# A change to a kernel

A Trainium2 kernel in Tile for eight cores. Each change is traced through the code before it is run; then its result is given, and at the end why.

## The inputs

From the reference program:

~~~python
kernel_name = 'mk_metaformer_d1_conv_nhwc256_r2_0e5ce5'
~~~

The reference program's inputs, by name, type and shape, before any split over the cores:

~~~text
x: bfloat16 [1, 192, 192, 128]
L0_conv_l_pair: bfloat16 [1, 192, 192, 128]
L0_conv_protein_pair: bfloat16 [1, 192, 192, 128]
L0_conv_inter_pair: bfloat16 [1, 192, 192, 128]
L0_conv_z_mask: bfloat16 [1, 192, 192]
L0_conv_ln_g: bfloat16 [128]
L0_conv_ln_b: bfloat16 [128]
L0_conv_lnc_g: bfloat16 [64]
L0_conv_lnc_b: bfloat16 [64]
L0_conv_Wg1: bfloat16 [128, 64]
L0_conv_bg1: bfloat16 [64]
L0_conv_Wg2: bfloat16 [128, 64]
L0_conv_bg2: bfloat16 [64]
L0_conv_Wg3: bfloat16 [128, 64]
L0_conv_bg3: bfloat16 [64]
L0_conv_W1: bfloat16 [128, 64]
L0_conv_b1: bfloat16 [64]
L0_conv_W2: bfloat16 [128, 64]
L0_conv_b2: bfloat16 [64]
L0_conv_W3: bfloat16 [128, 64]
L0_conv_b3: bfloat16 [64]
L0_conv_Wend: bfloat16 [128, 128]
L0_conv_bend: bfloat16 [128]
L0_conv_Wsum: bfloat16 [64, 128]
L0_conv_bsum: bfloat16 [128]
L0_ffn_Wr: bfloat16 [128, 8]
L0_ffn_br: bfloat16 [8]
L0_ffn_W1: bfloat16 [8, 128, 256]
L0_ffn_b1: bfloat16 [8, 256]
L0_ffn_W2: bfloat16 [8, 256, 128]
L0_ffn_b2: bfloat16 [8, 128]
L0_ffn_gamma: bfloat16 [128]
L0_ffn_beta: bfloat16 [128]
~~~

## The kernel

This version passes the check below. Parts that the changes do not touch are left out, as marked.

~~~python
import concourse.bass as bass
import concourse.tile as tile
from concourse import mybir
from concourse.libnrt import PhysicalAddress, logical_to_physical_core_id
from concourse.kernels.custom_comms.operand import get_peer_info
from concourse.masks import make_identity
A = mybir.ActivationFunctionType
ALU = mybir.AluOpType
AX = mybir.AxisListType
BF = mybir.dt.bfloat16
F32 = mybir.dt.float32
I32 = mybir.dt.int32
RG = [list(range(8))]
MAGIC = float(0x5F3759DF)
NTOK = 192 * 192
CAP = 5760.0
def input_shard_spec():
    s = ("core_a", "core_b", "hbm")
    return {
        "x": (None, s, None, None),
        "L0_conv_inter_pair": (None, s, None, None),
        "L0_conv_z_mask": (None, s, None),
        "L0_conv_l_pair": (None, None, s, None),
        "L0_conv_protein_pair": (None, None, s, None),
    }
def kernel(tc, ins, outs):
    nc = tc.nc
    V, S, P, T, SP = nc.vector, nc.scalar, nc.gpsimd, nc.tensor, nc.sync
# ... lines 29 to 33 left out
    ):
        wk = tc.sbuf_pool(name="work", bufs=2)
        wk_cm, wk = wk, wk.__enter__()
        sm_cm = tc.psum_pool(name="small", bufs=1)
        smp = sm_cm.__enter__()
        class _Tr:
            tile = staticmethod(lambda sh, dt, name, tag: smp.tile(sh, dt, name=name, tag=tag, bufs=2 if tag == "tr" else 1))
        class _St:
            tile = staticmethod(lambda sh, dt, name, tag: smp.tile(sh, dt, name=name, tag="st", bufs=1))
        trp, stp = _Tr, _St
        def mm(n=128, name="mm"):
            return mmp.tile([128, 2, 512], F32, name=name, tag="mm")
        ident = cst.tile([128, 128], BF, name="ident")
        make_identity(nc, ident[:])
        xv = ins["x"][:, :, :, :].rearrange("b r s c -> (b r s) c")
        ipv = ins["L0_conv_inter_pair"][:, :, :, :].rearrange("b r s c -> (b r s) c")
        ppv = ins["L0_conv_protein_pair"][:, :, :, :].rearrange("b i k c -> (b i) k c")
        lpv = ins["L0_conv_l_pair"][:, :, :, :].rearrange("b i k c -> (b i) k c")
        def load_row(v, u, nm):
            t = wk.tile([128, 2, 6, 128], BF, name=nm, tag="nat", bufs=4)
            SP.dma_start(
                out=t[:], in_=v[1536 * u:1536 * u + 1536, :].rearrange("(h p a) c -> p h a c", h=2, p=128)
            )
            return t
        def load_col(v, u, nm, perm):
            t = wk.tile([96, 2, 8, 128], BF, name=nm, tag="nat", bufs=4)
            if perm:
                for hi in range(2):
                    SP.dma_start(out=t[:, hi], in_=v[:, 8 * u:8 * u + 8, :].rearrange(
                        "(a h b) k c -> h a b k c", h=2, b=4)[hi])
                return t
            SP.dma_start(out=t[:], in_=v[:, 8 * u:8 * u + 8, :].rearrange("(i p) k c -> p i k c", p=96))
            return t
        x_nat = [load_row(xv, u, f"x_nat{u}") for u in range(3)]
        mrow = cst.tile([1, 24 * 192], BF, name="mrow")
        SP.dma_start(out=mrow[:], in_=ins["L0_conv_z_mask"][:, :, :].rearrange("b r s -> b (r s)"))
        mnat = cst.tile([24, 192], BF, name="mnat")
        SP.dma_start(out=mnat[:], in_=ins["L0_conv_z_mask"][:, :, :].rearrange("b r s -> (b r) s"))
        wraw = cst.tile([128, 512], BF, name="wraw")
        rows = cst.tile([1, 1408], BF, name="rows")
# ... lines 74 to 90 left out
        def row(n):
            o, w = offs[n]
            return rows[:, o:o + w]
        m_hc = big.tile([128, 3, 768], BF, name="m_hc", offset=49152)
# ... lines 95 to 99 left out
        wsraw = cst.tile([64, 128], BF, name="wsraw")
        S.dma_start(out=wsraw[:], in_=ins["L0_conv_Wsum"][:, :])
        cmat = cst.tile([128, 128], BF, name="cmat")
        V.tensor_scalar(cmat[:], ident[:], 1.0 / 128, None, ALU.subtract)
        cmat64 = cst.tile([64, 64], BF, name="cmat64")
        V.tensor_scalar(cmat64[:], ident[0:64, 0:64], 1.0 / 64, None, ALU.subtract)
        ones = cst.tile([8, 128], BF, name="ones")
        V.memset(ones[:], 1.0)
        inv = cst.tile([128, 1], BF, name="inv")
        V.memset(inv[:], 1.0 / 128)
        ind2 = cst.tile([128, 2], BF, name="ind2")
# ... lines 111 to 113 left out
        pc = stp.tile([128, 512], F32, name="pc", tag="st")
# ... lines 115 to 118 left out
        lncol = cst.tile([128, 4], F32, name="lncol")
        V.tensor_copy(lncol[:, 0:2], pc[:, 0:2])
        V.tensor_copy(lncol[0:64, 2:4], pc[0:64, 2:4])
        lnb = cst.tile([128, 2], BF, name="lnb")
        V.tensor_copy(lnb[:, 0:1], pc[:, 1:2])
        V.tensor_copy(lnb[0:64, 1:2], pc[0:64, 3:4])
        wscl = cst.tile([128, 512], BF, name="wscl")
# ... lines 126 to 128 left out
        wc = cst.tile([128, 512], BF, name="wc")
        S.copy(wc[:], pw[:, 0, :])
        pb = stp.tile([128, 512], F32, name="pb", tag="st")
# ... lines 132 to 141 left out
        colb = cst.tile([128, 8], F32, name="colb")
        V.tensor_copy(colb[:], pb[:, 0:8])
        pr = stp.tile([128, 512], F32, name="pr", tag="st")
# ... lines 145 to 147 left out
        row2 = cst.tile([1, 4, 128], BF, name="row2")
        for j in range(4):
            V.tensor_copy(row2[:, j, :], pr[0:1, 0:128])
        wss = cst.tile([64, 128], BF, name="wss")
        V.tensor_scalar(wss[:], wsraw[:], lncol[0:64, 2:3], None, ALU.mult)
        pws = stp.tile([128, 512], F32, name="pws", tag="st")
        for h in range(2):
            T.matmul(pws[64 * h:64 * h + 64, 0:128], cmat64[:], wss[:], start=True, stop=True)
        wsc = cst.tile([128, 128], BF, name="wsc")
        V.tensor_copy(wsc[:], pws[:, 0:128])
        def var_of(m, e2, n, pt, eps):
            m2 = wk.tile([128, 64], F32, name="nwm2", tag="nwm2", bufs=2)
            S.activation(m2[:pt, :n], m, A.Square)
            v = wk.tile([128, 64], F32, name="nwv", tag="nwv", bufs=3)
            V.scalar_tensor_tensor(v[:pt, :n], e2, eps, m2[:pt, :n], ALU.add, ALU.subtract)
            return v
        def newton(m, e2, n, pt, dst, eps, gain=1.0):
            rsqrt_of(var_of(m, e2, n, pt, eps), n, pt, dst, gain)
        def rsqrt_of(v, n, pt, dst, gain=1.0):
            y = wk.tile([128, 64], F32, name="nwy", tag="nwy", bufs=2)
            t = wk.tile([128, 64], F32, name="nwt", tag="nwt", bufs=2)
            w = wk.tile([128, 64], F32, name="nww", tag="nww", bufs=2)
            yi = y[:pt, :n].bitcast(I32)
            V.tensor_scalar(t[:pt, :n].bitcast(I32), v[:pt, :n].bitcast(I32), 1, None, ALU.logical_shift_right)
            V.tensor_scalar(yi, t[:pt, :n].bitcast(I32), -1.0, MAGIC, ALU.mult, ALU.add)
            V.scalar_tensor_tensor(t[:pt, :n], y[:pt, :n], 1.0, y[:pt, :n], ALU.mult, ALU.mult)
            V.tensor_tensor(t[:pt, :n], t[:pt, :n], v[:pt, :n], ALU.mult)
            V.tensor_scalar(w[:pt, :n], t[:pt, :n], 0.375 * gain, -1.25 * gain, ALU.mult, ALU.add)
            V.tensor_tensor(w[:pt, :n], w[:pt, :n], t[:pt, :n], ALU.mult)
            V.scalar_tensor_tensor(dst, w[:pt, :n], 1.875 * gain, y[:pt, :n], ALU.add, ALU.mult)
        GX = (1.0 + 1e-5) ** -0.5
        EX = 1e-11 / (1.0 + 1e-5)
        def bcast(rs, h, name):
            bc = trp.tile([128, 768], BF, name=name, tag="bc")
            for a in range(6):
                T.transpose(bc[:, 128 * a:128 * a + 128], rs[:, h, a:a + 1].to_broadcast([128, 128]), ident[:])
            return bc
        def stat_unit(st, u, tiles, pt, raw_t, sqeng):
            nt = len(tiles[0])
            raws = []
            for h in range(2):
                tr = trp.tile([128, 768], BF, name="tr", tag="tr")
                for a in range(nt):
                    T.transpose(tr[:, a * pt:(a + 1) * pt], tiles[h][a], ident[:pt, :pt])
                raw = raw_t(h)
                if pt == 128:
                    S.copy(raw.rearrange("p (t a) -> p t a", a=6), tr[:].rearrange("p (a t) -> p t a", a=6))
                else:
                    S.copy(raw, tr[:])
                sq = wk.tile([128, 768], BF, name="sq", tag="sq", bufs=3)
                (P if sqeng[h] == "p" else V).tensor_tensor(sq[:], raw, raw, ALU.mult)
                for a in range(6):
                    T.matmul(st[:, 12 * u + 6 * h + a, 0:1], raw[:, a * 128:(a + 1) * 128], inv[:], start=True, stop=True)
                    T.matmul(st[:, 12 * u + 6 * h + a, 1:2], sq[:, a * 128:(a + 1) * 128], inv[:], start=True, stop=True)
                raws.append(raw)
            return raws
        def rstd_of(st, eps, gain):
            rs = wk.tile([128, 6, 6], BF, name="rs", tag="rs", bufs=2)
            newton(st[:, :, 0], st[:, :, 1], 36, 128, rs[:].rearrange("p b a -> p (b a)"), eps, gain)
            return rs
        def scale_unit(raws, rs, u, xs):
            for h in range(2):
                bc = bcast(rs, 2 * u + h, "bc")
                V.tensor_tensor(xs[:, 768 * h:768 * h + 768], raws[h], bc[:], ALU.mult)
        def gate(xs, gi, vi, dst):
            G = mm(name="G")
            W = mm(name="Vv")
            for j in range(2):
                for h in range(2):
                    c0 = 768 * h + 384 * j
                    T.matmul(G[64 * h:64 * h + 64, j, 0:384], wc[:, 64 * gi:64 * gi + 64], xs[:, c0:c0 + 384],
                             start=True, stop=True)
            for j in range(2):
                for h in range(2):
                    c0 = 768 * h + 384 * j
                    T.matmul(W[64 * h:64 * h + 64, j, 0:384], wc[:, 64 * vi:64 * vi + 64], xs[:, c0:c0 + 384],
                             start=True, stop=True)
            sg = wk.tile([128, 2, 384], BF, name="sg", tag="sg", bufs=3)
            S.activation(sg[:], G[:, :, 0:384], A.Sigmoid, bias=colb[:, gi:gi + 1])
            V.scalar_tensor_tensor(dst.rearrange("p (j n) -> p j n", j=2), W[:, :, 0:384], colb[:, vi:vi + 1],
                                   sg[:], ALU.add, ALU.mult)
        d_ab1 = big.tile([96, 2, 8, 192], BF, name="d_ab1", offset=0)
        d_ab2 = big.tile([96, 2, 8, 192], BF, name="d_ab2", offset=6144)
        d_pp = big.tile([96, 2, 8, 192], BF, name="d_pp", offset=12288)
        d_lp = big.tile([96, 2, 8, 192], BF, name="d_lp", offset=18432)
        recv = big.tile([128, 12, 192], BF, name="recv", offset=73728)
        ssum = big.tile([9, 8], F32, name="ssum", offset=96768)
        shared = [d_ab1, d_ab2, d_pp, d_lp, recv, ssum]
        with tc.collective(replica_groups=RG, shared_outs=[t[:] for t in shared], sems=7) as cc:
            sems = cc.sems
            xraw = big.tile([128, 6, 768], BF, name="xraw", offset=78336)
            xs_x = big.tile([128, 24 * 192], BF, name="xs_x", offset=58368)
            s_ab1 = wk.tile([128, 3, 768], BF, name="s_ab1", tag="s_gate", bufs=2)
            s_ab2 = big.tile([96, 2, 8, 8, 24], BF, name="s_ab2", offset=24576)
            pm = stp.tile([128, 512], F32, name="pm", tag="st")
# ... lines 243 to 246 left out
            mask2 = cst.tile([96, 2, 24], BF, name="mask2")
            V.tensor_copy(mask2[:], pm[0:96, 0:48].rearrange("p (h r) -> p h r", h=2))
            def send_units(dst, src, u, sem):
                n = 0
                for h in range(2):
                    n += cc.remote_dma_broadcast_einops(
                        dst[32 * u:32 * u + 32, h],
                        src[64 * h:64 * h + 64, u].rearrange("c (k n) -> c k n", k=4),
                        remote_sem=sem, rearrange="R (S c) k n -> S (R k) c n")
                return n
            rawc = lambda h: wk.tile([128, 768], BF, name="rawc", tag="rawc", bufs=11)[:]
            def x_stat(st, u):
                nat = x_nat[u]
                return stat_unit(st, u, [[nat[:, h, a] for a in range(6)] for h in range(2)], 128,
                                 lambda h: xraw[:, 2 * u + h], "vp")
            def x_rest(u, raws, rs):
                scale_unit(raws, rs, u, xs_x[:, 1536 * u:1536 * u + 1536])
                ab1 = wk.tile([128, 768], BF, name="ab1", tag="ab1", bufs=2)
                gate(xs_x[:, 1536 * u:1536 * u + 1536], 0, 1, ab1[:])
                P.tensor_tensor(s_ab1[:, u], ab1[:], m_hc[:, u], ALU.mult)
                for hr in range(2):
                    r0 = 8 * u + 4 * hr
                    Q = mm(name="Q")
                    for h in range(2):
                        T.matmul(Q[0:96, h, :], ones[0:1, 0:96], row2[:].rearrange("o a b -> o (a b)"),
                                 start=True, stop=False)
                        for j in range(4):
                            lhs = xs_x[:, (r0 + j) * 192:(r0 + j + 1) * 192].rearrange(
                                "p (m h) -> p h m", h=2)[:, h]
                            T.matmul(Q[0:96, h, 128 * j:128 * j + 128], lhs, wc[:, 128:256],
                                     start=False, stop=j == 3)
                    Qv = Q[0:96].rearrange("p h (j g c) -> p h j g c", j=4, g=2)
                    sg2 = wk.tile([96, 2, 4, 64], BF, name="sg2", tag="sg2", bufs=2)
                    S.activation(sg2[:], Qv[:, :, :, 0, :], A.Sigmoid)
                    for h in range(2):
                        V.tensor_tensor(
                            s_ab2[:, h, :, :, 12 * hr + 4 * u:12 * hr + 4 * u + 4].rearrange("p s c r -> p r s c"),
                            Qv[:, h, :, 1, :].rearrange("p j (s c) -> p j s c", s=8),
                            sg2[:, h].rearrange("p j (s c) -> p j s c", s=8), ALU.mult)
                if u == 2:
                    tot = 0
                    for u2 in range(3):
                        tot += send_units(d_ab1, s_ab1, u2, sems[0])
                    cc.wait_inc(sems[0], tot, acquire=[d_ab1[:]])
                    s_ab2m = big.tile([96, 2, 8, 8 * 24], BF, name="s_ab2m", offset=30720)
                    for h in range(2):
                        P.tensor_tensor(
                            s_ab2m[:, h].rearrange("p s (c r) -> p (s c) r", r=24),
                            s_ab2[:, h].rearrange("p s c r -> p (s c) r"),
                            mask2[:, h:h + 1, :].to_broadcast([96, 64, 24]), ALU.mult)
                    n = cc.remote_dma_broadcast_einops(d_ab2[:], s_ab2m[:], remote_sem=sems[1],
                                                       rearrange="R p h S f -> S p h R f")
                    cc.wait_inc(sems[1], n, acquire=[d_ab2[:]])
            sg_t = {}
            def c_stat(v, nm, st, u):
                if u == 0:
                    sg_t[nm] = wk.tile([128, 3, 768], BF, name="s_" + nm, tag="s_gate", bufs=2)
                nat = load_col(v, u, f"{nm}_nat{u}", nm == "pp")
                return stat_unit(st, u, [[nat[:, i2, 4 * h + k if nm == "pp" else 2 * k + h] for k in range(4)
                                   for i2 in range(2)] for h in range(2)], 96, rawc, "vp")
            def c_rest(nm, gi, vi, dst, sem, u, raws, rs):
                xs = wk.tile([128, 1536], BF, name="xs_" + nm, tag="xs_c", bufs=2)
                scale_unit(raws, rs, u, xs[:])
                gate(xs, gi, vi, sg_t[nm][:, u])
                if u == 2:
                    tot = 0
                    if nm == "pp":
                        for u2 in range(3):
                            tot += send_units(dst, sg_t[nm], u2, sem)
                    else:
                        for h in range(2):
                            tot += cc.remote_dma_broadcast_einops(
                                dst[:, h], sg_t[nm][64 * h:64 * h + 64].rearrange("c u (k n) -> c (u k) n", k=4),
                                remote_sem=sem, rearrange="R (S c) k n -> S (R k) c n")
                    cc.wait_inc(sem, tot, acquire=[dst[:]])
            abip = big.tile([128, 3, 768], BF, name="abip", offset=67584)
            gm = big.tile([128, 6, 768], BF, name="gm", offset=87552)
            def ip_stat(st, u):
                nat = load_row(ipv, u, f"ip_nat{u}")
                return stat_unit(st, u, [[nat[:, h, a] for a in range(6)] for h in range(2)], 128, rawc, "vp")
            def ip_rest(u, raws, rs):
                xs_ip = wk.tile([128, 1536], BF, name="xs_ip", tag="xs_c", bufs=2)
                scale_unit(raws, rs, u, xs_ip[:])
                gip = wk.tile([128, 768], BF, name="gip", tag="gip", bufs=2)
                gate(xs_ip, 0, 1, gip[:])
                P.tensor_tensor(abip[:, u], ab3m[u][:], gip[:], ALU.mult)
            ab3m = {}
            def x_late(u):
                ab3 = wk.tile([128, 768], BF, name="ab3", tag="ab1", bufs=2)
                gate(xs_x[:, 1536 * u:1536 * u + 1536], 4, 5, ab3[:])
                ab3m[u] = wk.tile([128, 768], BF, name="ab3m", tag="ab3m", bufs=3)
                P.tensor_tensor(ab3m[u][:], ab3[:], m_hc[:, u], ALU.mult)
                for h in range(2):
                    b = 2 * u + h
                    E = mm(name="E")
                    for j in range(2):
                        c0 = 768 * b + 384 * j
                        T.matmul(E[:, j, 0:384], wc[:, 384:512], xs_x[:, c0:c0 + 384], start=True, stop=True)
                    S.activation(gm[:, b].rearrange("p (j n) -> p j n", j=2), E[:, :, 0:384], A.Sigmoid,
                                 bias=colb[:, 6:7])
            tensors = [
                (x_stat, x_rest, EX, GX),
                (lambda st, u: c_stat(lpv, "lp", st, u), lambda *a: c_rest("lp", 0, 1, d_lp, sems[3], *a), 1e-5, 1.0),
                (lambda st, u: c_stat(ppv, "pp", st, u), lambda *a: c_rest("pp", 2, 3, d_pp, sems[2], *a), 1e-5, 1.0),
                (ip_stat, ip_rest, 1e-5, 1.0),
            ]
            prev = None
            for stat, rest, eps, gain in tensors:
                st = stp.tile([128, 36, 2], F32, name="st", tag="st")
                raws = []
                for u in range(3):
                    raws.append(stat(st, u))
                    if prev:
                        prev[0](u, prev[1][u], prev[2])
                prev = (rest, raws, rstd_of(st, eps, gain))
            e_ab2 = big.tile([96, 2, 16, 96], BF, name="e_ab2", offset=36864)
# ... lines 363 to 365 left out
            for u in range(3):
                x_late(u)
            for u in range(3):
                prev[0](u, prev[1][u], prev[2])
            blk = big.tile([96, 2, 8, 192], BF, name="blk", offset=43008)
            for hi in range(2):
                for cg in range(2):
                    B = mm(name="B")
# ... lines 374 to 394 left out
            pmt = stp.tile([128, 512], F32, name="pmt", tag="st")
# ... lines 396 to 399 left out
            mtok = cst.tile([128, 6, 6], BF, name="mtok")
            V.tensor_copy(mtok[:].rearrange("p b a -> p (b a)"), pmt[:, 0:36])
            w1raw = big.tile([128, 8, 256], BF, name="w1raw", offset=97280)
            SP.dma_start(out=w1raw[:], in_=ins["L0_ffn_W1"][:, :, :].rearrange("e d f -> d e f"))
            w2raw = big.tile([128, 8, 2, 128], BF, name="w2raw", offset=101376)
            SP.dma_start(out=w2raw[:], in_=ins["L0_ffn_W2"][:, :, :].rearrange("e (h f) d -> f e h d", h=2))
            b1raw = cst.tile([16, 128], BF, name="b1raw")
            SP.dma_start(out=b1raw[:], in_=ins["L0_ffn_b1"][:, :].rearrange("e (h f) -> (e h) f", h=2))
            b2raw = cst.tile([8, 128], BF, name="b2raw")
            SP.dma_start(out=b2raw[:], in_=ins["L0_ffn_b2"][:, :])
            wr_raw = cst.tile([128, 9], BF, name="wr_raw")
            SP.dma_start(out=wr_raw[:, 0:8], in_=ins["L0_ffn_Wr"][:, :])
            V.memset(wr_raw[:, 8:9], 1.0 / 128)
            neg = cst.tile([128, 9], BF, name="neg")
            V.memset(neg[:], 0.0)
            V.memset(neg[:, 8:9], -1.0)
            tie = cst.tile([128, 8], F32, name="tie")
            P.iota(tie[:], pattern=[[1, 8]], base=0, channel_multiplier=0, allow_small_or_imprecise_dtypes=True)
            V.tensor_scalar(tie[:], tie[:], 2.0 ** -26, None, ALU.mult)
            w1c = big.tile([128, 8 * 256], BF, name="w1c", offset=105472)
# ... lines 420 to 425 left out
            w2mean = cst.tile([128, 16], F32, name="w2mean")
            V.tensor_reduce(w2mean[:], w2raw[:].rearrange("p e h d -> p (e h) d"), AX.X, ALU.add)
            V.tensor_scalar(w2mean[:], w2mean[:], 1.0 / 128, None, ALU.mult)
            w2c = big.tile([128, 16, 128], BF, name="w2c", offset=109568)
            P.tensor_tensor(w2c[:], w2raw[:].rearrange("p e h d -> p (e h) d"),
                            w2mean[:].unsqueeze(2).to_broadcast([128, 16, 128]), ALU.subtract)
            b2m = cst.tile([8, 1], F32, name="b2m")
            V.tensor_reduce(b2m[:], b2raw[:], AX.X, ALU.add)
            V.tensor_scalar(b2m[:], b2m[:], 1.0 / 128, None, ALU.mult)
            b2c = cst.tile([8, 3, 128], BF, name="b2c")
            for j in range(3):
                V.tensor_scalar(b2c[:, j], b2raw[:], b2m[:, 0:1], None, ALU.subtract)
            pw1 = stp.tile([128, 512], F32, name="pw1", tag="st")
# ... lines 439 to 443 left out
            b1c = cst.tile([128, 16], F32, name="b1c")
            V.tensor_copy(b1c[:], pw1[:, 0:16])
            rmat = cst.tile([9, 8], F32, name="rmat")
            V.tensor_scalar(rmat[:], pw1[0:9, 16:24], 1.0 / NTOK, None, ALU.mult)
            gammaB = cst.tile([128, 128], BF, name="gammaB")
            V.tensor_copy(gammaB[:], pw1[:, 128:256])
            brB = cst.tile([128, 8], F32, name="brB")
            V.tensor_copy(brB[:], pw1[:, 256:264])
            beta3 = cst.tile([1, 3, 128], BF, name="beta3")
# ... lines 453 to 457 left out
            pbr = stp.tile([128, 512], F32, name="pbr", tag="st")
# ... lines 459 to 461 left out
            bsrow = cst.tile([1, 128], BF, name="bsrow")
            V.tensor_copy(bsrow[:], pbr[0:1, 0:128])
            x1, xs1, x1b = [None] * 6, [None] * 6, [None] * 6
            lgt = stp.tile([128, 512], F32, name="lgt", tag="lgt")
            for u in range(3):
                Bs = wk.tile([128, 768], BF, name="Bs", tag="Bs", bufs=3)
                V.tensor_tensor(Bs[:], recv[:, 4 * u:4 * u + 4].rearrange("p i j -> p (i j)"), abip[:, u], ALU.add)
                Bq = wk.tile([128, 768], BF, name="Bq", tag="sq", bufs=3)
                S.activation(Bq[:], Bs[:], A.Square)
                st = trp.tile([128, 2, 6, 2], F32, name="stb", tag="tr")
# ... lines 472 to 474 left out
                rb = wk.tile([128, 6, 2], F32, name="rb", tag="rb", bufs=2)
                newton(st[:, 0], st[:, 1], 12, 128, rb[:], 1e-5)
                rbm = wk.tile([128, 6, 2], BF, name="rbm", tag="rbm", bufs=2)
                V.tensor_tensor(rbm[:], rb[:], mtok[:, 2 * u:2 * u + 2].rearrange("p h a -> p a h"), ALU.mult)
                bc = trp.tile([128, 768], BF, name="bcb", tag="bc")
# ... lines 480 to 483 left out
                Bn = wk.tile([128, 768], BF, name="Bn", tag="Bn", bufs=2)
                V.tensor_tensor(Bn[:], Bs[:], bc[:], ALU.mult)
                st2 = trp.tile([128, 2, 6, 2], F32, name="st2", tag="tr")
                for h in range(2):
# ... lines 488 to 494 left out
                    t1 = wk.tile([128, 768], BF, name="t1", tag="t1", bufs=3)
                    S.copy(t1[:].rearrange("p (j n) -> p j n", j=2), P2[:, :, 0:384])
                    tmp = wk.tile([128, 768], BF, name="tmp", tag="tmp", bufs=2)
                    V.tensor_tensor(tmp[:], t1[:], gm[:, b], ALU.mult)
                    x1[b] = wk.tile([128, 768], BF, name=f"x1_{b}", bufs=1)
                    V.tensor_tensor(x1[b][:], tmp[:], xraw[:, b], ALU.add)
                    sq1 = wk.tile([128, 768], BF, name="sq1", tag="sq", bufs=3)
# ... lines 502 to 505 left out
                r1 = wk.tile([128, 2, 6], BF, name="r1", tag="rs", bufs=3)
                newton(st2[:, :, :, 0], st2[:, :, :, 1], 12, 128, r1[:], 1e-5)
                for h in range(2):
                    b = 2 * u + h
                    bc1 = bcast(r1, h, "bc1")
                    xs1[b] = wk.tile([128, 768], BF, name=f"xs1_{b}", bufs=1)
# ... lines 512 to 515 left out
            lsum = cst.tile([9, 1], F32, name="lsum")
# ... lines 517 to 519 left out
            warm = cst.tile([9, 1], F32, name="warm")
            S.activation(warm[:], lsum[:], A.Exp, scale=0.0)
            for b in range(6):
# ... lines 523 to 529 left out
                x1b[b] = wk.tile([128, 768], BF, name=f"x1b{b}", bufs=1)
                S.copy(x1b[b][:].rearrange("p (j n) -> p j n", j=2), Xp[:, :, 0:384])
            stot = cst.tile([9, 1], F32, name="stot")
            V.tensor_reduce(stot[:], ssum[:], AX.X, ALU.add)
            lg = stp.tile([128, 8], F32, name="lg", tag="st")
            T.matmul(lg[:], stot[:].to_broadcast([9, 128]), rmat[:], start=True, stop=True)
            sm = cst.tile([128, 64], F32, name="sm")
# ... lines 537 to 539 left out
            def softmax_of(src, dst, k):
                mxx = cst.tile([128, 1], F32, name=f"mxx{k}")
                V.tensor_reduce(mxx[:], src, AX.X, ALU.max, negate=True)
                ss = cst.tile([128, 2], F32, name=f"ss{k}")
                S.activation(dst, src, A.Exp, bias=mxx[:], accum_out=ss[:, 0:1])
                V.reciprocal(ss[:, 1:2], ss[:, 0:1])
                V.tensor_scalar(dst, dst, ss[:, 1:2], None, ALU.mult)
# ... lines 547 to 556 left out
            idx = cst.tile([128, 8], mybir.dt.uint32, name="idx")
            V.max_index(out=idx[:], in_max=mx8, in_values=rw)
            tw = cst.tile([128, 8], F32, name="tw")
# ... lines 560 to 567 left out
            w1s = cst.tile([128, 2, 256], BF, name="w1s")
            w2s = cst.tile([128, 2, 256], BF, name="w2s")
            b1s = cst.tile([128, 2, 2], F32, name="b1s")
# ... lines 571 to 577 left out
            iot = cst.tile([8, 1], F32, name="iot")
            P.iota(iot[:], pattern=[[0, 1]], base=0, channel_multiplier=1, allow_small_or_imprecise_dtypes=True)
            idf = cst.tile([128, 2], F32, name="idf")
            V.tensor_copy(idf[:], idx[:, 0:2])
            wd2 = cst.tile([8, 2], F32, name="wd2")
            for k in range(2):
                V.tensor_scalar(wd2[:, k:k + 1], iot[:], idf[0:8, k:k + 1], tw[0:8, 2 + k:3 + k], ALU.is_equal, ALU.mult)
            wd = cst.tile([8, 1], BF, name="wd")
# ... lines 586 to 590 left out
            for b in range(6):
                hT = []
                for f in range(4):
                    H = mm(name="H")
# ... lines 595 to 597 left out
                    ht = wk.tile([128, 768], BF, name=f"ht{f}", tag=f"ht{f}", bufs=2)
# ... lines 599 to 601 left out
                U = up.tile([128, 2, 512], F32, name="U", tag="U")
# ... lines 603 to 615 left out
                s6 = wk.tile([128, 6, 6], F32, name="s6", tag="s6", bufs=2)
                for q in range(6):
                    V.bn_stats(s6[:, q], U[:, q // 3, (q % 3) * 128:(q % 3) * 128 + 128])
                d = wk.tile([128, 64], F32, name="dd", tag="dd", bufs=2)
# ... lines 620 to 622 left out
                v = wk.tile([128, 64], F32, name="nwv", tag="nwv", bufs=3)
                V.scalar_tensor_tensor(v[:, 0:6], d[:, 12:18], 1.0 / 128, d[:, 6:12], ALU.mult, ALU.add)
                rf = wk.tile([128, 6], F32, name="rf", tag="rf", bufs=2)
                rsqrt_of(v, 6, 128, rf[:])
                z = wk.tile([128, 768], BF, name="z", tag="z", bufs=2)
# ... lines 628 to 630 left out
                o_t = big.tile([128, 768], BF, name=f"ot{b}", offset=78336 + 1536 * b)
# ... lines 632 to 634 left out
        alls = [big.tile([128, 8, 768], BF, name=f"all{k}", offset=12288 * k) for k in range(6)]
# ... lines 636 to 642 left out
                def core(q):
                    return PhysicalAddress.from_phys(logical_to_physical_core_id(t0 + q, arm.node_id_4),
                                                     node_id=arm.node_id_4)
# ... lines 646 to 663 left out
~~~

## The check

Each version is built for the chip and then run in the instruction-level simulator with its race detector on. The run must end, and the outputs must be finite and agree with the reference within bounds. A version can fail by a data race, a semaphore race, a deadlock, NaN or inf, wrong values, a read of memory that it has not written, or a refusal by the build. The simulator fills memory that was never written with NaN and refuses most reads of bytes that still belong to an earlier tile. Tile gives a tile its slot at its first write; tiles of one tag take their slots in the order in which the code first writes them, while other ready work may be reordered; a deadlock over slots is found when the kernel is built.

## Change 1, to the kernel above

~~~diff
--- before.py
+++ after.py
@@ -69,7 +69,7 @@
         SP.dma_start(out=mrow[:], in_=ins["L0_conv_z_mask"][:, :, :].rearrange("b r s -> b (r s)"))
         mnat = cst.tile([24, 192], BF, name="mnat")
         SP.dma_start(out=mnat[:], in_=ins["L0_conv_z_mask"][:, :, :].rearrange("b r s -> (b r) s"))
-        wraw = cst.tile([128, 512], BF, name="wraw")
+        wraw = big.tile([128, 512], BF, name="wraw", offset=53760)
         rows = cst.tile([1, 1408], BF, name="rows")
         offs = {}
         pos = 0
@@ -122,7 +122,7 @@
         lnb = cst.tile([128, 2], BF, name="lnb")
         V.tensor_copy(lnb[:, 0:1], pc[:, 1:2])
         V.tensor_copy(lnb[0:64, 1:2], pc[0:64, 3:4])
-        wscl = cst.tile([128, 512], BF, name="wscl")
+        wscl = big.tile([128, 512], BF, name="wscl", offset=54784)
         V.tensor_scalar(wscl[:], wraw[:], lncol[:, 0:1], None, ALU.mult)
         pw = mm(name="pw")
         T.matmul(pw[:, 0, :], cmat[:], wscl[:], start=True, stop=True)
@@ -145,7 +145,7 @@
         o2 = offs["L0_conv_bg2"][0]
         T.matmul(pr[0:1, 0:128], lnb[:, 0:1], wraw[:, 128:256], start=True, stop=False)
         T.matmul(pr[0:1, 0:128], ones[0:1, 0:1], rows[:, o2:o2 + 128], start=False, stop=True)
-        row2 = cst.tile([1, 4, 128], BF, name="row2")
+        row2 = big.tile([1, 4, 128], BF, name="row2", offset=55808)
         for j in range(4):
             V.tensor_copy(row2[:, j, :], pr[0:1, 0:128])
         wss = cst.tile([64, 128], BF, name="wss")
@@ -161,20 +161,33 @@
             v = wk.tile([128, 64], F32, name="nwv", tag="nwv", bufs=3)
             V.scalar_tensor_tensor(v[:pt, :n], e2, eps, m2[:pt, :n], ALU.add, ALU.subtract)
             return v
+        def newton_steps(m, e2, n, dst, eps, gain=1.0):
+            m2 = wk.tile([128, 64], F32, name="nwm2", tag="nwm2", bufs=2)[:, :n]
+            v = wk.tile([128, 64], F32, name="nwv", tag="nwv", bufs=3)[:, :n]
+            y = wk.tile([128, 64], F32, name="nwy", tag="nwy", bufs=2)[:, :n]
+            t = wk.tile([128, 64], F32, name="nwt", tag="nwt", bufs=2)[:, :n]
+            w = wk.tile([128, 64], F32, name="nww", tag="nww", bufs=2)[:, :n]
+            return [
+                lambda: S.activation(m2, m, A.Square),
+                lambda: V.scalar_tensor_tensor(v, e2, eps, m2, ALU.add, ALU.subtract),
+            ] + rsqrt_steps(v, y, t, w, dst, gain)
+        def rsqrt_steps(v, y, t, w, dst, gain=1.0):
+            return [
+                lambda: V.tensor_scalar(t.bitcast(I32), v.bitcast(I32), 1, None, ALU.logical_shift_right),
+                lambda: V.tensor_scalar(y.bitcast(I32), t.bitcast(I32), -1.0, MAGIC, ALU.mult, ALU.add),
+                lambda: V.scalar_tensor_tensor(t, y, 1.0, y, ALU.mult, ALU.mult),
+                lambda: V.tensor_tensor(t, t, v, ALU.mult),
+                lambda: V.tensor_scalar(w, t, 0.375 * gain, -1.25 * gain, ALU.mult, ALU.add),
+                lambda: V.tensor_tensor(w, w, t, ALU.mult),
+                lambda: V.scalar_tensor_tensor(dst, w, 1.875 * gain, y, ALU.add, ALU.mult),
+            ]
         def newton(m, e2, n, pt, dst, eps, gain=1.0):
-            rsqrt_of(var_of(m, e2, n, pt, eps), n, pt, dst, gain)
+            for f in newton_steps(m, e2, n, dst, eps, gain):
+                f()
         def rsqrt_of(v, n, pt, dst, gain=1.0):
-            y = wk.tile([128, 64], F32, name="nwy", tag="nwy", bufs=2)
-            t = wk.tile([128, 64], F32, name="nwt", tag="nwt", bufs=2)
-            w = wk.tile([128, 64], F32, name="nww", tag="nww", bufs=2)
-            yi = y[:pt, :n].bitcast(I32)
-            V.tensor_scalar(t[:pt, :n].bitcast(I32), v[:pt, :n].bitcast(I32), 1, None, ALU.logical_shift_right)
-            V.tensor_scalar(yi, t[:pt, :n].bitcast(I32), -1.0, MAGIC, ALU.mult, ALU.add)
-            V.scalar_tensor_tensor(t[:pt, :n], y[:pt, :n], 1.0, y[:pt, :n], ALU.mult, ALU.mult)
-            V.tensor_tensor(t[:pt, :n], t[:pt, :n], v[:pt, :n], ALU.mult)
-            V.tensor_scalar(w[:pt, :n], t[:pt, :n], 0.375 * gain, -1.25 * gain, ALU.mult, ALU.add)
-            V.tensor_tensor(w[:pt, :n], w[:pt, :n], t[:pt, :n], ALU.mult)
-            V.scalar_tensor_tensor(dst, w[:pt, :n], 1.875 * gain, y[:pt, :n], ALU.add, ALU.mult)
+            y, t, w = [wk.tile([128, 64], F32, name=k, tag=k, bufs=2)[:, :n] for k in ("nwy", "nwt", "nww")]
+            for f in rsqrt_steps(v[:, :n], y, t, w, dst, gain):
+                f()
         GX = (1.0 + 1e-5) ** -0.5
         EX = 1e-11 / (1.0 + 1e-5)
         def bcast(rs, h, name):
@@ -182,33 +195,10 @@
             for a in range(6):
                 T.transpose(bc[:, 128 * a:128 * a + 128], rs[:, h, a:a + 1].to_broadcast([128, 128]), ident[:])
             return bc
-        def stat_unit(st, u, tiles, pt, raw_t, sqeng):
-            nt = len(tiles[0])
-            raws = []
-            for h in range(2):
-                tr = trp.tile([128, 768], BF, name="tr", tag="tr")
-                for a in range(nt):
-                    T.transpose(tr[:, a * pt:(a + 1) * pt], tiles[h][a], ident[:pt, :pt])
-                raw = raw_t(h)
-                if pt == 128:
-                    S.copy(raw.rearrange("p (t a) -> p t a", a=6), tr[:].rearrange("p (a t) -> p t a", a=6))
-                else:
-                    S.copy(raw, tr[:])
-                sq = wk.tile([128, 768], BF, name="sq", tag="sq", bufs=3)
-                (P if sqeng[h] == "p" else V).tensor_tensor(sq[:], raw, raw, ALU.mult)
-                for a in range(6):
-                    T.matmul(st[:, 12 * u + 6 * h + a, 0:1], raw[:, a * 128:(a + 1) * 128], inv[:], start=True, stop=True)
-                    T.matmul(st[:, 12 * u + 6 * h + a, 1:2], sq[:, a * 128:(a + 1) * 128], inv[:], start=True, stop=True)
-                raws.append(raw)
-            return raws
-        def rstd_of(st, eps, gain):
-            rs = wk.tile([128, 6, 6], BF, name="rs", tag="rs", bufs=2)
-            newton(st[:, :, 0], st[:, :, 1], 36, 128, rs[:].rearrange("p b a -> p (b a)"), eps, gain)
-            return rs
-        def scale_unit(raws, rs, u, xs):
-            for h in range(2):
-                bc = bcast(rs, 2 * u + h, "bc")
-                V.tensor_tensor(xs[:, 768 * h:768 * h + 768], raws[h], bc[:], ALU.mult)
+        queue = []
+        def main_op():
+            if queue:
+                queue.pop(0)()
         def gate(xs, gi, vi, dst):
             G = mm(name="G")
             W = mm(name="Vv")
@@ -226,6 +216,7 @@
             S.activation(sg[:], G[:, :, 0:384], A.Sigmoid, bias=colb[:, gi:gi + 1])
             V.scalar_tensor_tensor(dst.rearrange("p (j n) -> p j n", j=2), W[:, :, 0:384], colb[:, vi:vi + 1],
                                    sg[:], ALU.add, ALU.mult)
+            main_op()
         d_ab1 = big.tile([96, 2, 8, 192], BF, name="d_ab1", offset=0)
         d_ab2 = big.tile([96, 2, 8, 192], BF, name="d_ab2", offset=6144)
         d_pp = big.tile([96, 2, 8, 192], BF, name="d_pp", offset=12288)
@@ -246,6 +237,70 @@
                          ident[0:24, 0:24].rearrange("p (u h k) -> p h u k", u=3, h=2), start=True, stop=True)
             mask2 = cst.tile([96, 2, 24], BF, name="mask2")
             V.tensor_copy(mask2[:], pm[0:96, 0:48].rearrange("p (h r) -> p h r", h=2))
+            abip = big.tile([128, 3, 768], BF, name="abip", offset=67584)
+            gm = big.tile([128, 6, 768], BF, name="gm", offset=87552)
+            s_g = {"ab1": s_ab1}
+            nats, raws, rss, xss, sts, items, later = {}, {}, {}, {}, {}, [], []
+            def load(t, u):
+                if t == 0:
+                    return x_nat[u]
+                if t == 3:
+                    return load_row(ipv, u, f"ip_nat{u}")
+                return load_col((lpv, ppv)[t - 1], u, f"nat{t}_{u}", t == 2)
+            def stage_a(i):
+                t, u, h = i // 6, i % 6 // 2, i % 2
+                if h == 0:
+                    nats[t, u] = load(t, u)
+                nat = nats[t, u]
+                tr = trp.tile([128, 768], BF, name="tr", tag="tr")
+                if t in (0, 3):
+                    tiles, pt = [nat[:, h, a] for a in range(6)], 128
+                else:
+                    tiles, pt = [nat[:, i2, 4 * h + k if t == 2 else 2 * k + h] for k in range(4) for i2 in range(2)], 96
+                for a, tl in enumerate(tiles):
+                    T.transpose(tr[:, a * pt:(a + 1) * pt], tl, ident[:pt, :pt])
+                raw = xraw[:, 2 * u + h] if t == 0 else wk.tile([128, 768], BF, name="rawc", tag="rawc", bufs=12)[:]
+                raws[i] = raw
+                if pt == 128:
+                    S.copy(raw.rearrange("p (t a) -> p t a", a=6), tr[:].rearrange("p (a t) -> p t a", a=6))
+                else:
+                    S.copy(raw, tr[:])
+            sqs = {}
+            def stage_sq(i):
+                sqs[i] = wk.tile([128, 768], BF, name="sq", tag="sq", bufs=4)
+                if i >= 9 and i % 2:
+                    P.tensor_tensor(sqs[i][:], raws[i], raws[i], ALU.mult)
+                else:
+                    V.tensor_tensor(sqs[i][:], raws[i], raws[i], ALU.mult)
+                    main_op()
+            def stage_st(i):
+                t = i // 6
+                if i % 6 == 0:
+                    sts[t] = stp.tile([128, 36, 2], F32, name="st", tag="st")
+                for a in range(6):
+                    c = 6 * (i % 6) + a
+                    T.matmul(sts[t][:, c, 0:1], raws[i][:, a * 128:(a + 1) * 128], inv[:], start=True, stop=True)
+                    T.matmul(sts[t][:, c, 1:2], sqs[i][:, a * 128:(a + 1) * 128], inv[:], start=True, stop=True)
+                if i % 6 == 5:
+                    rss[t] = wk.tile([128, 6, 6], BF, name="rs", tag="rs", bufs=2)
+                    steps = newton_steps(sts[t][:, :, 0], sts[t][:, :, 1], 36,
+                                         rss[t][:].rearrange("p b a -> p (b a)"),
+                                         EX if t == 0 else 1e-5, GX if t == 0 else 1.0)
+                    steps[0]()
+                    steps[1]()
+                    queue.extend(steps[2:])
+            def stage_b(i):
+                t, u, h = i // 6, i % 6 // 2, i % 2
+                while i % 6 == 0 and queue:
+                    main_op()
+                if h == 0:
+                    xss[t, u] = (xs_x[:, 1536 * u:1536 * u + 1536] if t == 0 else
+                                 wk.tile([128, 1536], BF, name="xs", tag="xs_c", bufs=2)[:])
+                bc = bcast(rss[t], 2 * u + h, "bc")
+                V.tensor_tensor(xss[t, u][:, 768 * h:768 * h + 768], raws[i], bc[:], ALU.mult)
+                main_op()
+                if h == 1:
+                    items.extend(stage_c(t, u))
             def send_units(dst, src, u, sem):
                 n = 0
                 for h in range(2):
@@ -254,40 +309,35 @@
                         src[64 * h:64 * h + 64, u].rearrange("c (k n) -> c k n", k=4),
                         remote_sem=sem, rearrange="R (S c) k n -> S (R k) c n")
                 return n
-            rawc = lambda h: wk.tile([128, 768], BF, name="rawc", tag="rawc", bufs=11)[:]
-            def x_stat(st, u):
-                nat = x_nat[u]
-                return stat_unit(st, u, [[nat[:, h, a] for a in range(6)] for h in range(2)], 128,
-                                 lambda h: xraw[:, 2 * u + h], "vp")
-            def x_rest(u, raws, rs):
-                scale_unit(raws, rs, u, xs_x[:, 1536 * u:1536 * u + 1536])
+            tot = {1: 0, 2: 0, 0: 0}
+            def g_ab1(u):
                 ab1 = wk.tile([128, 768], BF, name="ab1", tag="ab1", bufs=2)
-                gate(xs_x[:, 1536 * u:1536 * u + 1536], 0, 1, ab1[:])
-                P.tensor_tensor(s_ab1[:, u], ab1[:], m_hc[:, u], ALU.mult)
-                for hr in range(2):
-                    r0 = 8 * u + 4 * hr
-                    Q = mm(name="Q")
-                    for h in range(2):
-                        T.matmul(Q[0:96, h, :], ones[0:1, 0:96], row2[:].rearrange("o a b -> o (a b)"),
-                                 start=True, stop=False)
-                        for j in range(4):
-                            lhs = xs_x[:, (r0 + j) * 192:(r0 + j + 1) * 192].rearrange(
-                                "p (m h) -> p h m", h=2)[:, h]
-                            T.matmul(Q[0:96, h, 128 * j:128 * j + 128], lhs, wc[:, 128:256],
-                                     start=False, stop=j == 3)
-                    Qv = Q[0:96].rearrange("p h (j g c) -> p h j g c", j=4, g=2)
-                    sg2 = wk.tile([96, 2, 4, 64], BF, name="sg2", tag="sg2", bufs=2)
-                    S.activation(sg2[:], Qv[:, :, :, 0, :], A.Sigmoid)
-                    for h in range(2):
-                        V.tensor_tensor(
-                            s_ab2[:, h, :, :, 12 * hr + 4 * u:12 * hr + 4 * u + 4].rearrange("p s c r -> p r s c"),
-                            Qv[:, h, :, 1, :].rearrange("p j (s c) -> p j s c", s=8),
-                            sg2[:, h].rearrange("p j (s c) -> p j s c", s=8), ALU.mult)
-                if u == 2:
-                    tot = 0
-                    for u2 in range(3):
-                        tot += send_units(d_ab1, s_ab1, u2, sems[0])
-                    cc.wait_inc(sems[0], tot, acquire=[d_ab1[:]])
+                gate(xss[0, u], 0, 1, ab1[:])
+                def mask():
+                    P.tensor_tensor(s_ab1[:, u], ab1[:], m_hc[:, u], ALU.mult)
+                    tot[0] += send_units(d_ab1, s_ab1, u, sems[0])
+                    if u == 2:
+                        cc.wait_inc(sems[0], tot[0], acquire=[d_ab1[:]])
+                later.append(mask)
+            def g_ab2(u, hr):
+                r0 = 8 * u + 4 * hr
+                Q = mm(name="Q")
+                for h in range(2):
+                    T.matmul(Q[0:96, h, :], ones[0:1, 0:96], row2[:].rearrange("o a b -> o (a b)"),
+                             start=True, stop=False)
+                    for j in range(4):
+                        lhs = xs_x[:, (r0 + j) * 192:(r0 + j + 1) * 192].rearrange("p (m h) -> p h m", h=2)[:, h]
+                        T.matmul(Q[0:96, h, 128 * j:128 * j + 128], lhs, wc[:, 128:256], start=False, stop=j == 3)
+                Qv = Q[0:96].rearrange("p h (j g c) -> p h j g c", j=4, g=2)
+                sg2 = wk.tile([96, 2, 4, 64], BF, name="sg2", tag="sg2", bufs=2)
+                S.activation(sg2[:], Qv[:, :, :, 0, :], A.Sigmoid)
+                for h in range(2):
+                    V.tensor_tensor(
+                        s_ab2[:, h, :, :, 12 * hr + 4 * u:12 * hr + 4 * u + 4].rearrange("p s c r -> p r s c"),
+                        Qv[:, h, :, 1, :].rearrange("p j (s c) -> p j s c", s=8),
+                        sg2[:, h].rearrange("p j (s c) -> p j s c", s=8), ALU.mult)
+                    main_op()
+                def send():
                     s_ab2m = big.tile([96, 2, 8, 8 * 24], BF, name="s_ab2m", offset=30720)
                     for h in range(2):
                         P.tensor_tensor(
@@ -297,76 +347,71 @@
                     n = cc.remote_dma_broadcast_einops(d_ab2[:], s_ab2m[:], remote_sem=sems[1],
                                                        rearrange="R p h S f -> S p h R f")
                     cc.wait_inc(sems[1], n, acquire=[d_ab2[:]])
-            sg_t = {}
-            def c_stat(v, nm, st, u):
+                if u == 2 and hr == 1:
+                    later.append(send)
+            def g_col(t, u):
                 if u == 0:
-                    sg_t[nm] = wk.tile([128, 3, 768], BF, name="s_" + nm, tag="s_gate", bufs=2)
-                nat = load_col(v, u, f"{nm}_nat{u}", nm == "pp")
-                return stat_unit(st, u, [[nat[:, i2, 4 * h + k if nm == "pp" else 2 * k + h] for k in range(4)
-                                   for i2 in range(2)] for h in range(2)], 96, rawc, "vp")
-            def c_rest(nm, gi, vi, dst, sem, u, raws, rs):
-                xs = wk.tile([128, 1536], BF, name="xs_" + nm, tag="xs_c", bufs=2)
-                scale_unit(raws, rs, u, xs[:])
-                gate(xs, gi, vi, sg_t[nm][:, u])
-                if u == 2:
-                    tot = 0
-                    if nm == "pp":
-                        for u2 in range(3):
-                            tot += send_units(dst, sg_t[nm], u2, sem)
-                    else:
+                    s_g[t] = wk.tile([128, 3, 768], BF, name=f"s_c{t}", tag="s_gate", bufs=2)
+                dst, sem = (d_lp, sems[3]) if t == 1 else (d_pp, sems[2])
+                gate(xss[t, u], 0 if t == 1 else 2, 1 if t == 1 else 3, s_g[t][:, u])
+                def send():
+                    if t == 2:
+                        tot[t] += send_units(dst, s_g[t], u, sem)
+                    elif u == 2:
                         for h in range(2):
-                            tot += cc.remote_dma_broadcast_einops(
-                                dst[:, h], sg_t[nm][64 * h:64 * h + 64].rearrange("c u (k n) -> c (u k) n", k=4),
+                            tot[t] += cc.remote_dma_broadcast_einops(
+                                dst[:, h], s_g[t][64 * h:64 * h + 64].rearrange("c u (k n) -> c (u k) n", k=4),
                                 remote_sem=sem, rearrange="R (S c) k n -> S (R k) c n")
-                    cc.wait_inc(sem, tot, acquire=[dst[:]])
-            abip = big.tile([128, 3, 768], BF, name="abip", offset=67584)
-            gm = big.tile([128, 6, 768], BF, name="gm", offset=87552)
-            def ip_stat(st, u):
-                nat = load_row(ipv, u, f"ip_nat{u}")
-                return stat_unit(st, u, [[nat[:, h, a] for a in range(6)] for h in range(2)], 128, rawc, "vp")
-            def ip_rest(u, raws, rs):
-                xs_ip = wk.tile([128, 1536], BF, name="xs_ip", tag="xs_c", bufs=2)
-                scale_unit(raws, rs, u, xs_ip[:])
+                    if u == 2:
+                        cc.wait_inc(sem, tot[t], acquire=[dst[:]])
+                later.append(send)
+            def g_ab3(u):
+                ab3 = wk.tile([128, 768], BF, name="ab3", tag="ab1", bufs=2)
+                gate(xss[0, u], 4, 5, ab3[:])
+                later.append(lambda: P.tensor_tensor(abip[:, u], ab3[:], m_hc[:, u], ALU.mult))
+            def g_ip(u):
                 gip = wk.tile([128, 768], BF, name="gip", tag="gip", bufs=2)
-                gate(xs_ip, 0, 1, gip[:])
-                P.tensor_tensor(abip[:, u], ab3m[u][:], gip[:], ALU.mult)
-            ab3m = {}
-            def x_late(u):
-                ab3 = wk.tile([128, 768], BF, name="ab3", tag="ab1", bufs=2)
-                gate(xs_x[:, 1536 * u:1536 * u + 1536], 4, 5, ab3[:])
-                ab3m[u] = wk.tile([128, 768], BF, name="ab3m", tag="ab3m", bufs=3)
-                P.tensor_tensor(ab3m[u][:], ab3[:], m_hc[:, u], ALU.mult)
-                for h in range(2):
-                    b = 2 * u + h
-                    E = mm(name="E")
-                    for j in range(2):
-                        c0 = 768 * b + 384 * j
-                        T.matmul(E[:, j, 0:384], wc[:, 384:512], xs_x[:, c0:c0 + 384], start=True, stop=True)
-                    S.activation(gm[:, b].rearrange("p (j n) -> p j n", j=2), E[:, :, 0:384], A.Sigmoid,
-                                 bias=colb[:, 6:7])
-            tensors = [
-                (x_stat, x_rest, EX, GX),
-                (lambda st, u: c_stat(lpv, "lp", st, u), lambda *a: c_rest("lp", 0, 1, d_lp, sems[3], *a), 1e-5, 1.0),
-                (lambda st, u: c_stat(ppv, "pp", st, u), lambda *a: c_rest("pp", 2, 3, d_pp, sems[2], *a), 1e-5, 1.0),
-                (ip_stat, ip_rest, 1e-5, 1.0),
-            ]
-            prev = None
-            for stat, rest, eps, gain in tensors:
-                st = stp.tile([128, 36, 2], F32, name="st", tag="st")
-                raws = []
-                for u in range(3):
-                    raws.append(stat(st, u))
-                    if prev:
-                        prev[0](u, prev[1][u], prev[2])
-                prev = (rest, raws, rstd_of(st, eps, gain))
+                gate(xss[3, u], 0, 1, gip[:])
+                later.append(lambda: P.tensor_tensor(abip[:, u], abip[:, u], gip[:], ALU.mult))
+            def g_e(b):
+                E = mm(name="E")
+                for j in range(2):
+                    c0 = 768 * b + 384 * j
+                    T.matmul(E[:, j, 0:384], wc[:, 384:512], xs_x[:, c0:c0 + 384], start=True, stop=True)
+                S.activation(gm[:, b].rearrange("p (j n) -> p j n", j=2), E[:, :, 0:384], A.Sigmoid,
+                             bias=colb[:, 6:7])
+            def stage_c(t, u):
+                if t == 0:
+                    return [lambda: g_ab1(u), lambda: g_ab2(u, 0), lambda: g_ab2(u, 1)]
+                if t == 3:
+                    return [lambda: g_ip(u)]
+                return [lambda: g_col(t, u)]
+            idle = [lambda u=u: g_ab3(u) for u in range(3)] + [lambda b=b: g_e(b) for b in range(6)]
+            LAG = 11
+            ET = mybir.EngineType
+            with tc.manual_schedule(engines={ET.PE, ET.Activation, ET.DVE, ET.Pool}):
+                i = 0
+                while i < 24 + LAG or items or idle or later or queue:
+                    now, later = later, []
+                    if i < 24:
+                        stage_a(i)
+                    for f in now:
+                        f()
+                    if items:
+                        items.pop(0)()
+                    elif idle and (0, 2) in xss and i > LAG + 8:
+                        idle.pop(0)()
+                    if 0 <= i - LAG < 24:
+                        stage_b(i - LAG)
+                    if i < 24:
+                        stage_sq(i)
+                    if 0 <= i - 2 < 24:
+                        stage_st(i - 2)
+                    i += 1
             e_ab2 = big.tile([96, 2, 16, 96], BF, name="e_ab2", offset=36864)
             for h in range(2):
                 P.tensor_copy(e_ab2[:, h].rearrange("p f (q m) -> p f q m", q=8),
                               d_ab2[:, h].rearrange("p q (f m) -> p f q m", f=16))
-            for u in range(3):
-                x_late(u)
-            for u in range(3):
-                prev[0](u, prev[1][u], prev[2])
             blk = big.tile([96, 2, 8, 192], BF, name="blk", offset=43008)
             for hi in range(2):
                 for cg in range(2):
@@ -473,7 +518,8 @@
                     T.matmul(st[:, 0, a, :], Bs[:, 128 * a:128 * a + 128], ind2[:], start=True, stop=True)
                     T.matmul(st[:, 1, a, :], Bq[:, 128 * a:128 * a + 128], ind2[:], start=True, stop=True)
                 rb = wk.tile([128, 6, 2], F32, name="rb", tag="rb", bufs=2)
-                newton(st[:, 0], st[:, 1], 12, 128, rb[:], 1e-5)
+                newton(st[:, 0].rearrange("p a h -> p (a h)"), st[:, 1].rearrange("p a h -> p (a h)"), 12, 128,
+                       rb[:].rearrange("p a h -> p (a h)"), 1e-5)
                 rbm = wk.tile([128, 6, 2], BF, name="rbm", tag="rbm", bufs=2)
                 V.tensor_tensor(rbm[:], rb[:], mtok[:, 2 * u:2 * u + 2].rearrange("p h a -> p a h"), ALU.mult)
                 bc = trp.tile([128, 768], BF, name="bcb", tag="bc")
@@ -504,7 +550,8 @@
                         T.matmul(st2[:, h, a, 0:1], x1[b][:, 128 * a:128 * a + 128], inv[:], start=True, stop=True)
                         T.matmul(st2[:, h, a, 1:2], sq1[:, 128 * a:128 * a + 128], inv[:], start=True, stop=True)
                 r1 = wk.tile([128, 2, 6], BF, name="r1", tag="rs", bufs=3)
-                newton(st2[:, :, :, 0], st2[:, :, :, 1], 12, 128, r1[:], 1e-5)
+                newton(st2[:].rearrange("p h a s -> p (h a) s")[:, :, 0], st2[:].rearrange("p h a s -> p (h a) s")[:, :, 1], 12, 128,
+                       r1[:].rearrange("p h a -> p (h a)"), 1e-5)
                 for h in range(2):
                     b = 2 * u + h
                     bc1 = bcast(r1, h, "bc1")
~~~

### Trace

1. Hunks in order.
 - `wraw`, `wscl`, `row2` leave `cst` for `big` at 53760, 54784 and 55808.
 - Newton becomes `newton_steps`/`rsqrt_steps`, closure lists over tags nwm2, nwv, nwy, nwt, nww.
 - `stat_unit`, `rstd_of`, `scale_unit` go; `queue`/`main_op` arrive, and `gate` calls `main_op`.
 - `abip` and `gm` are declared earlier. Stages a, sq, st, b and c replace the rest: rawc 11 to 12 bufs, sq 3 to 4, ab3m gone, and `abip` updated in place.
 - Sends move into `later`, and the d_ab1 and d_pp sends go out per unit.
 - A `tc.manual_schedule` loop with `LAG = 11` drives PE, Activation, DVE and Pool.
 - Two later `newton` calls get flattened operands.

2. Offsets. `m_hc` is 3*768*2 = 4608 bytes from 49152, ending at 53760. `wraw` takes 1024 bytes to 54784, `wscl` 1024 to 55808, `row2` 4*128*2 = 1024 to 56832. `xs_x` starts at 58368. Of the printed tiles only `alls[4]` (49152 to 61440) covers these bytes, at the end, long after `row2`'s last read in `g_ab2`. `abip` ends at 72192, below `recv` at 73728; `gm` ends at 96768, where `ssum` begins. The load of `wraw` is on a left-out line and uses that name. Space: `cst` loses 3072 bytes, ab3m frees 4608, rawc and sq add 1536 each, so the pools shrink.

3. Newton operands. `m2`, `v`, `y`, `t`, `w` are `[:, :n]` slices, 36 or 12 wide. `sts[t][:, :, 0]` is [128,36]; `st[:, 0]` flattened is [128,12]; `st2` flattened then `[:, :, 0]` is [128,12]; each destination matches. `scalar_tensor_tensor(v, e2, eps, m2, ...)` has one PSUM tensor and one SBUF tensor, within the PSUM page's limit of one PSUM tensor input for VectorE. The arithmetic is the old sequence. `rsqrt_of(v, 6, 128, rf[:])` slices `v` inside.

4. Is `rs` read before its delayed write is emitted? `stage_st(5)` runs at trip 7 and queues seven steps. `stage_b(0)` runs at trip 11, and `while i % 6 == 0 and queue: main_op()` drains the queue before `bcast`. For t=1 the steps arrive at trip 13 and `stage_b(6)` is at trip 17; for t=3, trips 25 and 29. Steps 0 and 1, the only readers of `st`, are emitted at once, so the single "st" slot is freed at trip 7 and `sts[1]` is first written at trip 8. `rs` has 2 slots: rs[t] is last read at trip 6t+16, and rs[t+2] is written no earlier than 6t+19.

5. rawc. At trip i, `stage_a(i)` writes raw i while raws i-11 to i-1 still await `stage_b`, which makes 12 live tiles for 12 slots. Raw i-12 was read by `stage_b(i-12)` at trip i-1. For sq, three are live at most (i-2, i-1, i) against 4 slots. `Bq` and `sq1` later name tag "sq" with `bufs=3`, as `r1` names tag "rs" with 3, but in another pool: `work` is closed and `work2` opened before them.

6. xs_c has 2 slots, and items are popped one per trip. Items arrive at trips 12, 14, 16 (three each), then 18, 20, 22, 24 and so on (one each). Pops of the nine x items run over trips 13 to 21; `g_col(1,0)` is popped at 22, `g_col(1,1)` at 23, `g_col(1,2)` at 24. xs[1,0] is first written at 17, xs[1,1] at 19, xs[1,2] at 21. So the third xs wants the slot of xs[1,0] one trip before that tile's readers are emitted. Does this lock up?

7. Following that inversion by engine: DVE stops at the multiply of `stage_b(10)`, trip 21, until PE runs the matmuls of `g_col(1,0)`. PE before those has: the bcast for `stage_b(10)`, whose bc slot was read by DVE at trip 20; `stage_st(19)`, whose square is made on Pool at trip 19; the transposes of `stage_a(22)`, whose tr slot was emptied by the copy of 20. That copy needs raw 8's slot, read at trip 19. None waits on the stopped multiply.

8. Next, G and W in `g_col(1,0)` need mm slots. The mm count is on a left-out line; with two slots they replace the Q tiles of trips 20 and 21, whose sigmoids and multiplies stand ahead of the stopped DVE instruction. ScalarE does stop at the copy of raw 22, since raw 10 is read by that same multiply, but the Q sigmoid precedes that copy and PE needs no further ScalarE result to issue G and W. PE thus reads xs[1,0] fully, the slot frees, and DVE and then ScalarE resume. With order kept per engine no cycle exists. If the builder demanded one global order over engines it would refuse here; the `engines={...}` argument suggests per-engine order.

9. Later xs tiles: xs[2,0] is written at 23 after `g_col(1,1)` in the same trip; xs[2,1] at 25 after the pop at 24; after that the backlog is gone and each tile is consumed in time.

10. `abip` order. Idle work starts when items are empty and i > 19: `g_ab3` at trips 26, 28, 30, masked writes to `abip[:, u]` at 27, 29, 31. `g_ip(0)` is popped at 31 with its in-place multiply at 32; units 1 and 2 at 34 and 36. Every write precedes its read on the same Pool sequence, with Tile tracking the dependency.

11. s_gate has 2 slots: s_ab1, s_c1, then s_c2, first written at trip 25. The last s_ab1 send is emitted at trip 20. nat has 4 slots: the tile of (3,2) replaces that of pp unit 1, whose transposes were at trips 14 and 15. ab1 tiles are consumed one trip after they are written.

12. Semaphores. `tot[0]` sums three sends and `cc.wait_inc(sems[0], tot[0], ...)` comes after the third; `tot[2]` likewise, `tot[1]` only at u == 2. Counts equal the old ones, each semaphore keeps one destination, and wait order stays 0, 1, 3, 2. `s_ab2m` is sent at trip 22, after all six `g_ab2` pieces have written `s_ab2`.

13. Closures. `later` is rebound in `kernel`, and nested functions see the new list through the shared variable. `u` and `b` are bound by default arguments or by the call. The while condition includes `later` and `queue`, so the last Pool multiplies are emitted.

14. Weighing: no missing write, shape fault or count error is found. The riskiest access is the first write of xs[1,2] at trip 21, ahead of the readers of xs[1,0]; it closes because the G and W matmuls in `gate` wait on nothing behind that write. A pass is forecast, with a slot deadlock at build as the main alternative.

Verdict before the run: it passes the check (chance of passing: 69 in 100).

### Result

The version passed the check.

## Why change 1 passed

A near version read memory that it had not written, or went out of bounds:

~~~text
concourse.bass_interp.WorkerFailure: Worker process crashed during simulation: 1 (exit code 1), 5 (exit code 1), 6 (exit code 1), 8 (exit code 1)
Worker 1 raised RuntimeError: Attempt to read data for sbuf tensor abip_246 (id: 40) accessed memory that's uninitialized
(The other workers' errors are in this exception's `raised`, and on stderr.)
~~~

From that version to this one:

~~~diff
--- before.py
+++ after.py
@@ -387,6 +387,5 @@
                     return [lambda: g_ip(u)]
                 return [lambda: g_col(t, u)]
-            idle = [f for u in range(3) for f in
-                    (lambda u=u: g_ab3(u), lambda u=u: g_e(2 * u), lambda u=u: g_e(2 * u + 1))]
+            idle = [lambda u=u: g_ab3(u) for u in range(3)] + [lambda b=b: g_e(b) for b in range(6)]
             LAG = 11
             ET = mybir.EngineType
~~~

The place where this most easily breaks is the in-place gate of `abip`. `g_ip` queues `P.tensor_tensor(abip[:, u], abip[:, u], gip[:], ALU.mult)`, so `g_ab3(u)` must queue its masked write to the same slice first. The code sets that order by hand inside `tc.manual_schedule`: idle work runs only when `items` is empty, at trips 26, 28, 30, 32, 34 and then from 36 on.

With `[lambda u=u: g_ab3(u) for u in range(3)] + ...` the three `g_ab3` calls take trips 26, 28 and 30, and their writes are emitted at 27, 29 and 31. `g_ip` is popped at 31, 33 and 35, and its multiplies are emitted at 32, 34 and 36, so every slice is written first.

The near version put two `g_e` calls behind each `g_ab3`. Its `g_ab3` calls then fall at trips 26, 32 and 37, with writes at 27, 33 and 38. Units 0 and 1 still come in time, but unit 2 is read at 36 and written at 38. The message names `abip_246` as uninitialized. It does not name the slice; by this count unit 2 is the only one read before it is written. The deciding rule, that a tile's read must be emitted after its write, comes from the code and the message.

On a chip. No chip run of this version is shown, and a pass in the simulator leaves that open.

The trace in hindsight. Step 10 decided the real risk: recounted, the writes at 27, 29 and 31 precede the multiplies at 32, 34 and 36. Step 14 instead ranked the early write of xs[1,2] at trip 21 as riskiest, while the near version's run shows that the `abip` order was the one that broke.

Step 8 rested on a left-out mm slot count and on a guess that order is kept per engine. The pass settles that the build accepts this slot inversion and finds no deadlock. The left-out load of `wraw` in step 2 also gave no error in the run.

To carry over. When a hand-ordered work list replaces straight code and a product is turned into an in-place update, count the trip of each unit's first write against that of its in-place read. Do so for the last unit too: in the near version units 0 and 1 were in order and only unit 2 was not.
